# A change to a kernel

A Trainium2 kernel in raw Bass. Each change is traced through the code before it is run; then its result is given, and at the end why.

## The inputs

From the reference program:

~~~python
kernel_name = 'mk_conv_preact_d2_conv_nchw64_c01b0d'
~~~

The reference program's inputs, by name, type and shape:

~~~text
x: float32 [4, 64, 256, 256]
L0_conv_w_hidden: float32 [384, 64]
L0_conv_b_hidden: float32 [384]
L0_conv_w_dw: float32 [384, 3, 3]
L0_conv_b_dw: float32 [384]
L0_conv_w_proj: float32 [64, 128]
L0_conv_b_proj: float32 [64]
L0_conv_ln_w: float32 [128]
L0_conv_ln_b: float32 [128]
L1_conv_w_reduce: float32 [64, 64]
L1_conv_b_reduce: float32 [64]
L1_conv_bn_gamma: float32 [64]
L1_conv_bn_beta: float32 [64]
L1_conv_w_span: float32 [9, 64]
L1_conv_b_span: float32 [9]
L1_conv_w_conv2: float32 [64, 64, 3, 3]
L1_conv_b_conv2: float32 [64]
~~~

## The kernel

This version passes the check below. Parts that the changes do not touch are left out, as marked.

~~~python
from contextlib import ExitStack
import numpy as np
import concourse.bass as bass
from concourse import mybir
ALU = mybir.AluOpType
ACT = mybir.ActivationFunctionType
AX_X = mybir.AxisListType.X
F32 = mybir.dt.float32
F16 = mybir.dt.float16
BF16 = mybir.dt.bfloat16
EXP_AND_LN = 6
RMAX = bass.bass_isa.ReduceOp.max
# ... lines 13 to 17 left out
R = 8
# ... lines 19 to 30 left out
def build_program(nc, A, NI, S):
# ... lines 32 to 42 left out
    with ExitStack() as ctx:
        def sb(name, shape, dt=F32):
            return ctx.enter_context(nc.sbuf_tensor(name, shape, dt))
        def sem(name):
            return ctx.enter_context(nc.semaphore(name))
# ... lines 48 to 77 left out
        with ExitStack() as ph:
            def tsb(name, shape, dt=F32):
                return ph.enter_context(nc.sbuf_tensor(name, shape, dt))
# ... lines 81 to 103 left out
            stored = ph.enter_context(nc.semaphore("zeros_stored"))
# ... lines 105 to 116 left out
            def _(sp):
# ... lines 118 to 121 left out
                with nc.allow_non_contiguous_dma(reason="short rows of the transforms, once"):
                    for part in range(2):
                        for half in range(2):
                            for to, of, n in ((0, 2 * half, 2), (2, 4 + 30 * half, 30)):
                                lo, src = C * part + 32 * half + to, C * part + of
                                sp.dma_start(dft[C * half:C * half + C, part, to:to + n],
# ... lines 128 to 149 left out
                sp.dma_start(y1[:, 0:R, :], zrow[:, 0:R, :]).then_inc(stored, 16)
                n = 16
                for r0 in range(R + ROWS, Y1R, 18):
                    k = min(18, Y1R - r0)
                    sp.dma_start(y1[:, r0:r0 + k, :], zrow[:, 0:k, :]).then_inc(stored, 16)
                    n += 16
                sp.wait_ge(stored, n)
# ... lines 157 to 167 left out
            def _(v):
# ... lines 169 to 182 left out
                then(v.scalar_tensor_tensor(idft[:], idft[:], own_sign[:, 0:1], idft_other[:], ALU.mult, ALU.add))
                then(v.tensor_tensor(sums[:], dft[:, 0, 0:2], dft[:, 1, 0:2], ALU.add))
# ... lines 185 to 189 left out
                then(v.tensor_tensor(b_proj[:], b_proj[:], y_shift[:], ALU.add))
# ... lines 191 to 193 left out
                then(v.tensor_tensor(btap[:], btap[:], bd[:], ALU.add))
# ... lines 195 to 219 left out
                for n, to in enumerate((hid_lo, hid_bias_top)):
                    then(v.tensor_scalar(hid_tmp[:], hid_b[:], row_sel[:, 2 * n + 1:2 * n + 2], None, ALU.mult))
                    then(v.scalar_tensor_tensor(to[C:P], hid_b_hi[C:P], row_sel[C:P, 2 * n:2 * n + 1], hid_tmp[C:P],
                                                ALU.mult, ALU.add))
# ... lines 224 to 238 left out
                then(v.scalar_tensor_tensor(btap[:], b_hi[:], b_sel[:, 0:1], btap[:], ALU.mult, ALU.add))
                then(v.tensor_copy(w_lo_one[C:P, 1, :], btap[C:P]))
        def group_norm_params(blk_sems, v, layer, mv, tmp, i0, i1, averages):
# ... lines 242 to 249 left out
            then(v.tensor_tensor(tmp[:, 1, :], tmp[:, 0, :], var, ALU.add))
# ... lines 251 to 256 left out
            v.tensor_scalar(tmp[:, 2, :], tmp[:, 2, :], 0.0, GN_EPS, ALU.max, ALU.add).then_inc(asked, 1)
# ... lines 258 to 315 left out
        with ExitStack() as ph:
            def tsb(name, shape, dt=F32):
                return ph.enter_context(nc.sbuf_tensor(name, shape, dt))
            def tsem(name):
                return ph.enter_context(nc.semaphore(name))
# ... lines 321 to 420 left out
            def _(sp):
# ... lines 422 to 428 left out
                def store(row, b):
                    for h in range(2):
                        sp.dma_start(y1[:, bass.ds(row, R), 2 * GCOL * h:2 * GCOL * h + 2 * GCOL],
                                     ys[b][C * h:C * h + C]).then_inc(y_stored[b], 16)
# ... lines 433 to 436 left out
                def body(i, first, stats, image, last):
                    if stats:
# ... lines 439 to 441 left out
                        else:
                            row, read = sp.snap(row), sp.snap(i + 0)
                            sp.wait_ge(xs_read, read)
                            load_stats(row)
                    for b in range(2):
                        if not (last and b == 1):
                            of, halves_before = i * 2 * R + (b + 2) * R, i * 4 + 2 * b + 2
                            if not first:
                                of, halves_before = sp.snap(of), sp.snap(halves_before)
                            sp.wait_ge(xn_made, halves_before)
                            load(of, b)
                        if not (first and b == 0):
                            to, of_res, pairs_before = i * 2 * R + b * R, i * 2 * R + (b + 1) * R + 1, i * 4 + 2 * b
                            if not first:
                                to, of_res, pairs_before = sp.snap(to), sp.snap(of_res), sp.snap(pairs_before)
                            sp.wait_ge(pair_ready, pairs_before)
                            load_res(of_res, 1 - b)
                            store(to, 1 - b)
# ... lines 460 to 466 left out
                store(NS * R, 1)
# ... lines 468 to 472 left out
            def _(pool):
# ... lines 474 to 485 left out
                def imaginary(i, k, any_before):
# ... lines 487 to 492 left out
                    nc.gpsimd.tensor_tensor(u[:], u[:], u_im[:], ALU.add).then_inc(u_step, 1)
# ... lines 494 to 742 left out
            def _(v):
# ... lines 744 to 792 left out
                def taps(i, k, n0, n1):
                    v_out = by_column(v_s[k % 4][:])
                    for n in range(n0, n1):
# ... lines 796 to 801 left out
                        v.scalar_tensor_tensor(v_out, hidden_v[:, 1 + dc:GCOL + 1 + dc, 1 + dr:R + 1 + dr], tap_w[:, t:t + 1],
                                               v_out, ALU.mult, ALU.add).then_inc(v_tapped, 1)
                def means(i, k):
                    v.wait_ge(u_step, i * 8 + k)
                    v.tensor_reduce(u_mean[:], u[:].rearrange("p (t c) -> p t c", t=4), AX_X, ALU.add).then_inc(u_summed, 1)
                    v.wait_ge(u_summed, i * 8 + k)
                    v.tensor_scalar(u_mean[:], u_mean[:], 1.0 / P, None, ALU.mult).then_inc(means_ready, 1)
                def finish(i, k):
# ... lines 810 to 821 left out
                    v.scalar_tensor_tensor(out, b_var[:].rearrange("p (c r) -> p r c", r=R), b_proj[:, 0:1],
                                           x_res[sb_][:, :, GCOL * m:GCOL * m + GCOL], ALU.add, ALU.add).then_inc(fin_read, 1)
                    v.wait_ge(fin_read, done)
                    v.tensor_tensor(out, out, t_n[:].rearrange("p (c r) -> p r c", r=R), ALU.add).then_inc(fin_step, 1)
# ... lines 826 to 838 left out
                def next_means(image):
# ... lines 840 to 843 left out
                    then(v.tensor_tensor(tmp[:, 1, :], tmp[:, 0, :], var, ALU.add))
                    v.tensor_copy(tmp[:, 0, :], mean).then_inc(gn_asked, 1)
                def next_variance(image):
# ... lines 847 to 852 left out
                    v.tensor_scalar(tmp[:, 2, :], tmp[:, 2, :], 0.0, GN_EPS, ALU.max, ALU.add).then_inc(gn_asked, 1)
                def next_params(image):
# ... lines 855 to 857 left out
                    then(v.tensor_scalar(g_root[:, 2:3], g_root[:, 2:3], -0.5, 1.5, ALU.mult, ALU.add))
# ... lines 859 to 914 left out
        with ExitStack() as ph:
            def tsb(name, shape, dt=F32):
                return ph.enter_context(nc.sbuf_tensor(name, shape, dt))
            def tsem(name):
                return ph.enter_context(nc.semaphore(name))
# ... lines 920 to 940 left out
            def _(sp):
# ... lines 942 to 944 left out
                def load(i, b, first):
                    rows = [(i * 4 + b) * R + (R + 4 * h) for h in range(2)]
                    if not first:
                        rows = [sp.snap(row) for row in rows]
# ... lines 949 to 991 left out
            def _(v):
# ... lines 993 to 1019 left out
                then(v.tensor_tensor(rmv[:, :, 0], rmv[:, :, 0], const[:], ALU.add))
                then(v.tensor_scalar(rmv[:, :, 0], rmv[:, :, 0], vecs[:, 0:1], None, ALU.add))
                then(v.tensor_tensor(const[:], rmv[:, :, 0], rmv[:, :, 0], ALU.mult))
                then(v.tensor_tensor(rmv[:, :, 1], rmv[:, :, 1], const[:], ALU.add))
                then(v.tensor_reduce(acc[:, 0:2], rmv[:].rearrange("p i k -> p k i"), AX_X, ALU.add))
                v.tensor_copy(acc[:, 2:4], acc[:, 0:2]).then_inc(asked, 1)
                v.wait_ge(answered, 4)
                then(v.tensor_scalar(acc[:, 4:6], bank[1][:, 0:2], 1.0 / NI, None, ALU.mult))
                then(v.tensor_tensor(acc[:, 6:7], acc[:, 4:5], acc[:, 4:5], ALU.mult))
                then(v.tensor_tensor(acc[:, 7:8], acc[:, 5:6], acc[:, 6:7], ALU.subtract))
                v.tensor_scalar(acc[:, 7:8], acc[:, 7:8], 0.0, BN_EPS, ALU.max, ALU.add).then_inc(asked, 1)
                v.wait_ge(answered, 5)
                then(v.reciprocal(acc[:, 7:8], acc[:, 7:8]))
                then(v.tensor_tensor(bn_alpha[:], acc[:, 7:8], vecs[:, 1:2], ALU.mult))
                then(v.tensor_tensor(acc[:, 6:7], vecs[:, 0:1], acc[:, 4:5], ALU.subtract))
                then(v.scalar_tensor_tensor(bn_shift[:], acc[:, 6:7], bn_alpha[:, 0:1], vecs[:, 2:3], ALU.mult, ALU.add))
                for kind, src in ((0, gn_scale), (4, gn_bias)):
                    for i in range(NI):
                        lo = S * i + 1
                        then(v.tensor_copy(tab1[:, lo:lo + S, kind:kind + 4],
                                           src[:, 1:2, i:i + 1].to_broadcast([P, S, 4])))
                    nxt = tab1[C:P, 0:S * (NI - 1) + 1:S, :] if NI > 1 else tab1[C:P, 0:1, :]
                    for col in (1, 3):
                        then(v.tensor_copy(nxt[:, :, kind + col], src[C:P, 1, :]))
                    then(v.memset(tab1[C:P, S:NS + 1:S, kind + 2:kind + 3], 0.0))
                    then(v.memset(tab1[0:C, S:NS + 1:S, kind + 3:kind + 4], 0.0))
        with ExitStack() as ph:
            def tsb(name, shape, dt=F32):
                return ph.enter_context(nc.sbuf_tensor(name, shape, dt))
            def tsem(name):
                return ph.enter_context(nc.semaphore(name))
            xa = [tsb(f"xa{b}", [P, 4, W]) for b in range(2)]
            xb = [tsb(f"xb{b}", [P, 5, W]) for b in range(4)]
            x_mid = [tsb(f"x_mid{b}", [P, 4, WP]) for b in range(4)]
            x_up = [tsb(f"x_up{b}", [P, 4, WP]) for b in range(2)]
            x_down = [tsb(f"x_down{b}", [P, 4, WP]) for b in range(2)]
            par = [tsb(f"par1_{b}", [P, 10]) for b in range(4)]
            rn = tsb("rn", [P, 1024])
            prod = [tsb(f"prod{k}", [P, 1024]) for k in range(9)]
            part_sum = tsb("part_sum", [P, 1024])
            ab = tsb("ab", [P, 1024])
            z = [tsb(f"z{b}", [P, 5, WP]) for b in range(2)]
            ab2 = [tsb(f"ab2_{b}", [P, 1024]) for b in range(2)]
            res = [tsb(f"res{b}", [P, 1024]) for b in range(2)]
            k_parts = tsb("k_parts", [P, 3, 256], BF16)
            kern_parts = [tsb(f"kern_parts{b}", [P, 512], BF16) for b in range(4)]
            sel = tsb("sel", [P, 9, P], BF16)
            sel_f = tsb("sel_f", [P, 9, P])
            span_w = tsb("span_w", [P, 32])
            span_b = tsb("span_b", [P, 1])
            conv_w = tsb("conv_w", [P, 6, P])
            conv_b = tsb("conv_b", [P, 1])
            neg_b = tsb("neg_b", [P, 1])
            w_loaded = tsem("w1_loaded")
            xa_loaded = [tsem(f"xa_loaded{b}") for b in range(2)]
            xb_loaded = [tsem(f"xb_loaded{b}") for b in range(4)]
            zeroed = tsem("zeroed1")
            par_ready = tsem("par1_ready")
            mid_normed = tsem("mid_normed")
            up_normed = tsem("up_normed")
            down_normed = tsem("down_normed")
            r_done = tsem("r_done")
            rn_ready = tsem("rn_ready")
            kern_made = tsem("kern_made")
            high_made = tsem("high_made")
            rest_made = tsem("rest_made")
            second_made = tsem("second_made")
            third_made = tsem("third_made")
            parts_stored = tsem("parts_stored")
            parts_stacked = [tsem(f"parts_stacked{b}") for b in range(2)]
            sel_ready = tsem("sel_ready")
            kern_done = tsem("kern_done")
            prod_ready = tsem("prod_ready")
            pool_step = tsem("pool_step")
            x_step = tsem("x_step")
            exp_step = tsem("exp_step")
            log_ready = tsem("log_ready")
            z_written = tsem("z_written")
            row_copied = tsem("row_copied")
            z_ready = tsem("z_ready")
            conv_done = [tsem(f"conv_done{h}") for h in range(2)]
            exp2_step = tsem("exp2_step")
            log2_ready = tsem("log2_ready")
            resid_added = [tsem(f"resid_added{h}") for h in range(2)]
            out_ready = tsem("out_ready")
            out_stored = [tsem(f"out_stored{b}") for b in range(2)]
            blk = ph.enter_context(nc.Block())
            b_kern = (bank_pair[0], bank_pair[1])
            b_x = bank_pair[2]
            b_c = (bank[6], bank[7])
            b_r = bank[7]
            k_rest = bank[7][:, 256:512]
            flat = lambda t: t[:].rearrange("p a b -> p (a b)")
            by_half = lambda t: t.rearrange("p (w f) -> p w f", w=2)
            by_row = lambda t: t.rearrange("p (r w) -> p r w", w=W)
            NB1 = N1 // 4
            def run1(eng, body):
                body(0, True)
                if NB1 > 1:
                    with eng.Fori(1, NB1) as i:
                        body(i, False)
            @blk.sync
            def _(sp):
                def load_a(r, r1, b):
                    sp.dma_start(xa[b % 2][0:C], y1_by_parity[:, 1, bass.ds(r, 4), :]).then_inc(xa_loaded[b % 2], 16)
                    sp.dma_start(xa[b % 2][C:P], y1_by_parity[:, 0, bass.ds(r1, 4), :]).then_inc(xa_loaded[b % 2], 16)
                def load_b(r, b):
                    sp.dma_start(xb[b][C:P], y1_by_parity[:, 1, bass.ds(r, 5), :]).then_inc(xb_loaded[b], 16)
                    sp.dma_start(xb[b][0:C], y1_by_parity[:, 0, bass.ds(r, 5), :]).then_inc(xb_loaded[b], 16)
                def store(r, b):
                    for h in range(2):
                        sp.dma_start(out_by_parity[:, h, bass.ds(r, 4), :], by_row(res[b][C * h:C * h + C]))\
                            .then_inc(out_stored[b], 16)
                def stack_parts(made, b):
                    sp.wait_ge(third_made, made)
                    sp.dma_start(k_stack[b % 2].rearrange("q j p f -> (q j) p f"), k_parts[:]).then_inc(parts_stored, 16)
                def stack_back(h, b):
                    for p in range(3):
                        sp.dma_start(by_half(kern_parts[b][C * h + 18 * p:C * h + 18 * p + 18]),
                                     k_stack[b % 2, 2 * h:2 * h + 2, 0:18, p, :].rearrange("w j f -> j w f")).then_inc(parts_stacked[b % 2], 16)
                def body(i, first):
# ... lines 1141 to 1160 stand in the diff
                sp.wait_ge(zeroed, 2)
                for p in range(3):
                    for h in range(2):
                        sp.dma_start(sel_f[C * h + 18 * p:C * h + 18 * p + 18], A["sel"][0:18]).then_inc(w_loaded, 16)
                for dst, name in ((conv_w[:], "conv_w"), (conv_b[:], "conv_b"), (span_w[:], "span_w")):
                    sp.dma_start(dst, A[name][:, 0:32] if name == "span_w" else A[name]).then_inc(w_loaded, 16)
                for q in range(4):
                    sp.dma_start(span_b[32 * q:32 * q + 18], A["span_b"][0:18]).then_inc(w_loaded, 16)
                for u in range(2):
                    load_a(4 * u, 4 * u + 1, u)
                    load_b(4 * u, u)
                stack_parts(1, 0)
                sp.wait_ge(parts_stored, 16)
                for h in range(2):
                    stack_back(h, 0)
                run1(sp, body)
                for b in range(2):
                    sp.wait_ge(out_stored[b], 32 * ((N1 - 2 - b) // 2))
                for b in range(2):
                    sp.wait_ge(parts_stacked[b], 96 * (N1 // 2 + 1 - b))
                sp.wait_ge(xa_loaded[0], 32 * (N1 // 2 + 1))
                sp.wait_ge(xa_loaded[1], 32 * (N1 // 2 + 1))
                sp.wait_ge(xb_loaded[0], 32 * (N1 // 4 + 1))
                sp.wait_ge(xb_loaded[1], 32 * (N1 // 4 + 1))
            @blk.gpsimd
            def _(pool):
                for t in x_mid + x_up + x_down + z:
                    last = nc.gpsimd.memset(t[:], 0.0)
                last.then_inc(zeroed, 1)
                for t in kern_parts + [sel_f, span_b]:
                    last = nc.gpsimd.memset(t[:], 0.0)
                last.then_inc(zeroed, 1)
# ... lines 1193 to 1203 stand in the diff
                                pool.wait_ge(x_step, i * 8 + 2 * k)
                            if n:
# ... lines 1206 to 1211 stand in the diff
                def select(n, b, j):
                    for h in range(2):
                        px = slice(C * h, C * h + C)
                        last = pe.matmul(b_kern[j % 2][:, h, :], sel[px, n, :], kern_parts[b][px, :], start=True, stop=True)
                    last.then_inc(kern_done, 1)
                def r_product(b, h):
                    pe.matmul(b_r[:], wr[:], x_mid[b][:, 2 * h:2 * h + 2, 1:W + 1], start=True, stop=True).then_inc(r_done, 1)
                def weights():
                    for q in range(4):
                        last = pe.matmul(b_r[32 * q:32 * q + 32, 0:256], span_w[:], rn[:, 256 * q:256 * q + 256],
                                         start=True, stop=True)
                    last.then_inc(kern_made, 1)
                def conv(b, h, products):
                    for n in products:
                        j, dc = n // 3, n % 3
                        last = pe.matmul(b_c[h][:], conv_w[:, n, :], z[b][:, 2 * h + j:2 * h + j + 2, dc:dc + W],
                                         start=n == 0, stop=n == 5)
                    if n == 5:
                        last.then_inc(conv_done[h], 1)
                def body(i, first):
                    for k in range(4):
                        b = k % 2
                        any_1, any_2 = not (first and k < 1), not (first and k < 2)
                        for n in range(2, 9):
                            pe.wait_ge(prod_ready, i * 36 + (9 * k + n - 1))
                            select(n, k, 9 * k + n)
                            if n == 3 and any_2:
                                conv(b, 0, (4, 5))
                                pe.wait_ge(third_made, i * 4 + (k + 2))
                                conv(b, 1, (0,))
                            if n == 4 and any_2:
                                conv(b, 1, (1, 2, 3))
                            if n == 6 and any_2:
                                conv(b, 1, (4, 5))
                            if n == 7 and any_1:
                                pe.wait_ge(z_ready, i * 4 + k)
                                if any_2:
                                    pe.wait_ge(resid_added[0], i * 4 + (k - 1))
                                conv(1 - b, 0, (0,))
                        pe.wait_ge(mid_normed, i * 4 + (k + 3))
                        if any_2:
                            pe.wait_ge(resid_added[1], i * 4 + (k - 1))
                        else:
                            pe.wait_ge(third_made, i * 4 + (k + 2))
                        r_product((k + 2) % 4, 0)
                        if any_1:
                            conv(1 - b, 0, (1,))
                        pe.wait_ge(prod_ready, i * 36 + (9 * k + 8))
                        pe.wait_ge(parts_stacked[(k + 1) % 2], i * 192 + (48 * (k + 1 - (k + 1) % 2) + 96))
                        select(0, (k + 1) % 4, 9 * k + 9)
                        pe.wait_ge(rn_ready, i * 8 + (2 * k + 5))
                        r_product((k + 2) % 4, 1)
                        pe.wait_ge(prod_ready, i * 36 + (9 * k + 9))
                        select(1, (k + 1) % 4, 9 * k + 10)
                        if any_1:
                            conv(1 - b, 0, (2,))
                        pe.wait_ge(rn_ready, i * 8 + (2 * k + 6))
                        weights()
                        if any_1:
                            conv(1 - b, 0, (3,))
                pe.wait_ge(w_loaded, 16 * 13)
                pe.wait_ge(sel_ready, 1)
                for u in range(2):
                    pe.wait_ge(mid_normed, u + 1)
                    if u:
                        pe.wait_ge(third_made, u)
                    r_product(u, 0)
                    pe.wait_ge(rn_ready, 2 * u + 1)
                    r_product(u, 1)
                    pe.wait_ge(rn_ready, 2 * u + 2)
                    weights()
                pe.wait_ge(parts_stacked[0], 96)
                select(0, 0, 0)
                select(1, 0, 1)
                run1(pe, body)
            @blk.scalar
            def _(act):
                def params(u, b):
                    act.copy(par[b][:], tab1[:, bass.ds(u, 1), :].rearrange("p a k -> p (a k)")).then_inc(par_ready, 1)
                def norm(u, b, src, s0, dst, col):
                    p = par[b]
                    act.activation(dst[:, 0:3, 1:W + 1], src[:, s0:s0 + 3, :], ACT.Identity,
                                   bias=p[:, 4:5], scale=p[:, 0:1])
                    return act.activation(dst[:, 3, 1:W + 1], src[:, s0 + 3, :], ACT.Identity,
                                          bias=p[:, 4 + col:5 + col], scale=p[:, col:col + 1])
                def norm_mid(u, b, before):
                    act.wait_ge(xa_loaded[b % 2], (u - b % 2) * 16 + 32)
                    act.wait_ge(par_ready, u + 1)
                    if before:
                        act.wait_ge(prod_ready, (u - 3) * 9)
                    norm(u, b, xa[b % 2], 0, x_mid[b], 1).then_inc(mid_normed, 1)
                def norm_up(u, b):
                    act.wait_ge(xb_loaded[b], (u - b) * 8 + 32)
                    if not isinstance(u, int) or u >= 2:
                        act.wait_ge(prod_ready, (u - 2) * 9 + 3)
                    norm(u, b, xb[b], 0, x_up[b % 2], 2).then_inc(up_normed, 1)
                def norm_down(u, b):
                    if not isinstance(u, int) or u >= 2:
                        act.wait_ge(prod_ready, (u - 1) * 9)
                    norm(u, b, xb[b], 1, x_down[b % 2], 3).then_inc(down_normed, 1)
                def z_abs(i, k, any_before):
                    act.wait_ge(x_step, i * 8 + 2 * k)
                    if any_before:
                        act.wait_ge(z_written, i * 4 + (k - 1))
                    act.activation(ab[:], flat(b_x), ACT.Abs).then_inc(exp_step, 1)
                def z_exp(i, k):
                    act.wait_ge(exp_step, i * 8 + (2 * k - 1))
                    act.activation(ab[:], ab[:], ACT.Exp, scale=-1.0).then_inc(exp_step, 1)
                def z_log(i, k):
                    act.wait_ge(exp_step, i * 8 + 2 * k)
                    act.activation(ab[:], ab[:], ACT.Ln, bias=1.0).then_inc(log_ready, 1)
                def edge_rows(i, k):
                    b, masks = (k - 1) % 2, par[(k - 1) % 4][:, 8:10]
                    act.wait_ge(z_written, i * 4 + k)
                    act.activation(z[1 - b][:, 0, 1:W + 1], z[b][:, 4, 1:W + 1], ACT.Copy, scale=masks[:, 0:1]).then_inc(row_copied, 1)
                    act.wait_ge(row_copied, i * 4 + k)
                    act.activation(z[b][:, 4, 1:W + 1], z[b][:, 4, 1:W + 1], ACT.Copy, scale=masks[:, 1:2]).then_inc(z_ready, 1)
                def bn_relu(u, h):
                    act.wait_ge(r_done, u * 2 + (h + 1))
                    if h == 0 and not (isinstance(u, int) and u == 0):
                        act.wait_ge(kern_made, u + 0)
                    act.activation(rn[:, 512 * h:512 * h + 512], b_r[:], ACT.Relu, bias=bn_shift[:, 0:1],
                                   scale=bn_alpha[:, 0:1]).then_inc(rn_ready, 1)
                def high_parts(u, before):
                    act.wait_ge(kern_made, u + 1)
                    if before:
                        act.wait_ge(parts_stored, u * 16)
                    act.activation(k_parts[:, 0, :], b_r[:, 0:256], ACT.Identity, bias=span_b[:, 0:1]).then_inc(high_made, 1)
                def second_parts(u):
                    act.wait_ge(rest_made, u + 1)
                    act.copy(k_parts[:, 1, :], k_rest).then_inc(second_made, 1)
# ... lines 1343 to 1349 stand in the diff
                    act.activation(ab2[b][:], ab2[b][:], ACT.Exp, scale=-1.0).then_inc(exp2_step, 1)
                def conv_log(v, b):
                    act.wait_ge(exp2_step, v * 3 + 3)
                    act.activation(ab2[b][:], ab2[b][:], ACT.Ln, bias=1.0).then_inc(log2_ready, 1)
                def body(i, first):
                    for k in range(4):
                        any_1, any_2 = not (first and k < 1), not (first and k < 2)
                        u1, b1 = i * 4 + (k + 1), (k + 1) % 4
                        u2, b2 = i * 4 + (k + 2), (k + 2) % 4
                        v, bv = i * 4 + (k - 2), k % 2
                        second_parts(u1)
                        norm_up(u1, b1)
                        if any_1:
                            z_abs(i, k, any_2)
                            z_exp(i, k)
                        if any_2:
                            conv_abs(v, bv, 0, not (first and k < 4))
                        if any_1:
                            z_log(i, k)
                        params(u2, b2)
                        norm_mid(u2, b2, not (first and k < 2))
                        if any_1:
                            edge_rows(i, k)
                        if any_2:
                            conv_abs(v, bv, 1, False)
                            conv_exp(v, bv)
                        bn_relu(u2, 0)
                        norm_down(u1, b1)
                        bn_relu(u2, 1)
                        if any_2:
                            conv_log(v, bv)
                        high_parts(u2, True)
                act.add_instruction(mybir.InstLoadActFuncSet(name=nc.get_next_instruction_name(),
                                                             act_func_set_id=EXP_AND_LN, engine=mybir.EngineType.Activation, ins=[], outs=[]))
                act.wait_ge(zeroed, 2)
                act.wait_ge(w_loaded, 16 * 13)
                params(0, 0)
                params(1, 1)
                norm_mid(0, 0, False)
                norm_mid(1, 1, False)
                norm_up(0, 0)
                norm_down(0, 0)
                for u in range(2):
                    bn_relu(u, 0)
                    bn_relu(u, 1)
                    high_parts(u, u > 0)
                    if u == 0:
                        second_parts(u)
                run1(act, body)
            @blk.vector
            def _(v):
                def add_to_x(of):
                    v.tensor_tensor(flat(b_x), flat(b_x), of[:], ALU.add).then_inc(x_step, 1)
                def z_finish(i, k, any_before):
                    b = (k - 1) % 2
                    v.wait_ge(log_ready, i * 4 + k)
                    if any_before:
                        v.wait_ge(conv_done[0], i * 4 + (k - 1))
                    if not (isinstance(i, int) and k < 3):
                        v.wait_ge(conv_done[1], i * 4 + (k - 2))
                    v.scalar_tensor_tensor(z[b][:, 1:5, 1:W + 1], by_row(flat(b_x)), 0.0, by_row(ab[:]),
                                           ALU.max, ALU.add).then_inc(z_written, 1)
                def rest(u):
                    v.wait_ge(high_made, u + 1)
                    if not (isinstance(u, int) and u == 0):
                        v.wait_ge(third_made, u + 0)
                    v.scalar_tensor_tensor(k_rest, b_r[:, 0:256], span_b[:, 0:1], k_parts[:, 0, :], ALU.add, ALU.subtract)\
                        .then_inc(rest_made, 1)
                def third_parts(u):
                    v.wait_ge(second_made, u + 1)
                    v.tensor_tensor(k_parts[:, 2, :], k_rest, k_parts[:, 1, :], ALU.subtract).then_inc(third_made, 1)
                def residual(i, k, age, h):
                    b, rb = (k - age) % 2, (k - age) % 4
                    strip = i * 4 + (k - age)
                    part = slice(512 * h, 512 * h + 512)
                    if h:
                        v.wait_ge(exp2_step, i * 12 + (3 * (k - age) + 2))
                    else:
                        v.wait_ge(exp2_step, i * 12 + (3 * (k - age) + 1))
                        if not (isinstance(i, int) and k - age < 2):
                            v.wait_ge(out_stored[b], (strip - 2 - b) * 16 + 32)
                    v.wait_ge(xb_loaded[rb], (strip - rb) * 8 + 32)
                    v.scalar_tensor_tensor(res[b][:, part], b_c[h][:], neg_b[:, 0:1], flat(xb[rb])[:, part],
                                           ALU.max, ALU.add).then_inc(resid_added[h], 1)
                def body(i, first):
                    for k in range(4):
                        b = k % 2
                        any_1, any_2 = not (first and k < 1), not (first and k < 2)
                        for n, (dr, dc) in enumerate(TAPS):
# ... lines 1439 to 1446 left out
                            to = flat(b_x) if n == 7 else prod[n][:]
                            v.tensor_tensor(by_row(to), by_row(flat(b_kern[(9 * k + n) % 2])), src[:, :, 1 + dc:1 + dc + W],
# ... lines 1449 to 1597 left out
~~~

## The check

Each version is built for the chip and then run in the instruction-level simulator with its race detector on. The run must end, and the outputs must be finite and agree with the reference within bounds. A version can fail by a data race, a semaphore race, a deadlock, NaN or inf, wrong values, a read of memory that it has not written, or a refusal by the build. The simulator fills memory that was never written with NaN and refuses most reads of bytes that still belong to an earlier tile. The race detector takes semaphore waits and drains, with what follows from them, as order. Queue order serves between TensorE's matmuls and transposes, except in the row-tile case below; on another engine it does not order a compute instruction's write after an earlier compute instruction's read, whatever the distance. It also counts as data races, when nothing orders them, two engines on one PSUM bank and 32-partition quadrant, reads included; two matmuls from different row tiles of one tiling mode into one bank and quadrant; and two Pool instructions in which different Q7 cores both read or both write the same 16 partitions, the cores being counted from each operand's start partition. A wait on an engine's compute instruction covers its earlier compute instructions. Most reads of SBUF or PSUM bytes last written under another tensor's name are refused, padding included.

## Change 1, to the kernel above

~~~diff
--- before.py
+++ after.py
@@ -1141,20 +1141,20 @@
                     for k in range(4):
                         to, of, of_a, of_a1 = (i * 16 + n for n in (4 * (k - 3), 4 * (k + 2), 4 * (k + 2), 4 * (k + 2) + 1))
                         normed_before, made, given = i * 4 + (k + 1), i * 4 + (k + 2), i * 4 + (k - 1)
-                        given_out, stored = i * 4 + (k - 2), i * 64 + 16 * (k + 2)
+                        given_out16, stored = i * 64 + 16 * (k - 2), i * 64 + 16 * (k + 2)
                         if not first:
                             to, of, of_a, of_a1 = (sp.snap(n) for n in (to, of, of_a, of_a1))
                             normed_before, made, given = (sp.snap(n) for n in (normed_before, made, given))
-                            given_out, stored = sp.snap(given_out), sp.snap(stored)
+                            given_out16, stored = sp.snap(given_out16), sp.snap(stored)
                         sp.wait_ge(mid_normed, normed_before)
                         load_a(of_a, of_a1, k % 2)
                         stack_parts(made, k + 1)
-                        if not (first and k < 3):
-                            sp.wait_ge(out_ready, given_out)
-                            store(to, (k + 1) % 2)
                         sp.wait_ge(parts_stored, stored)
                         for h in range(2):
                             stack_back(h, (k + 1) % 4)
+                        if not (first and k < 3):
+                            sp.wait_ge(out_ready, given_out16)
+                            store(to, (k + 1) % 2)
                         if not (first and k < 2):
                             sp.wait_ge(resid_added[1], given)
                         load_b(of, (k + 2) % 4)
@@ -1193,11 +1193,9 @@
                 def body(i, first):
                     for k in range(4):
                         if not (first and k < 3):
-                            b = (k - 3) % 2
                             pool.wait_ge(resid_added[0], i * 4 + (k - 2))
                             pool.wait_ge(resid_added[1], i * 4 + (k - 2))
                             pool.wait_ge(log2_ready, i * 4 + (k - 2))
-                            nc.gpsimd.tensor_tensor(res[b][:], res[b][:], ab2[b][:], ALU.add).then_inc(out_ready, 1)
                         for n in range(6):
                             pool.wait_ge(prod_ready, i * 36 + (9 * k + n + 2))
                             if n == 0 and not (first and k == 0):
@@ -1206,6 +1204,9 @@
                                 pool.wait_ge(pool_step, i * 24 + (6 * k + n))
                             nc.gpsimd.tensor_tensor(part_sum[:], prod[0][:] if n == 0 else part_sum[:], prod[n + 1][:], ALU.add)\
                                 .then_inc(pool_step, 1)
+                            if n == 0 and not (first and k < 3):
+                                b = (k - 3) % 2
+                                nc.gpsimd.dma_start(res[b][:], ab2[b][:], accum_op=ALU.add).then_inc(out_ready, 16)
                 run1(pool, body)
             @blk.tensor
             def _(pe):
@@ -1343,7 +1344,7 @@
                 def conv_abs(v, b, h, ring_used):
                     act.wait_ge(conv_done[h], v + 1)
                     if ring_used:
-                        act.wait_ge(out_ready, v - 1)
+                        act.wait_ge(out_ready, v * 16 - 16)
                     act.activation(ab2[b][:, 512 * h:512 * h + 512], b_c[h][:], ACT.Abs, bias=conv_b[:, 0:1]).then_inc(exp2_step, 1)
                 def conv_exp(v, b):
                     act.wait_ge(exp2_step, v * 3 + 2)
~~~

### Trace

1. The diff, hunk by hunk.
 - SP body: `given_out` becomes `given_out16 = i * 64 + 16 * (k - 2)`. The `out_ready` wait and `store` move below `stack_back`.
 - Pool body: the `tensor_tensor` on `res[b]` and `ab2[b]` goes. Its three waits stay. After the n == 0 add there is now `nc.gpsimd.dma_start(res[b][:], ab2[b][:], accum_op=ALU.add).then_inc(out_ready, 16)`.
 - ACT `conv_abs`: the wait becomes `v * 16 - 16`.

2. Counts. Pool in body K issues the DMA for strip K-3, so strip n leaves in body n+3 and `out_ready` reaches 16(n+1) once strips 0..n are all done. SP at first trip k=3 waits 16, which is strip 0. At i=1, k=0 it waits 64-32=32, strip 1. ACT at v=2 waits 16, strip 0, the last user of `ab2[0]`. At v=7 it waits 96, strips up to 5. The arithmetic agrees, last trip included: the last body covers strip N1-4, as the closing wait on `out_stored` does. Lines 1449 to 1597 are left out; no verdict rests on them for the tail.

3. Is the operand legal? An accumulating DMA belongs to the GpSimd queue, and both sides are [128, 1024] fp32 in SBUF with dim 0 as partitions. No cast occurs and the destination names each element once. This closes on legality.

4. Are the DMA's data ordered? `res[b]` is written by both `residual` halves, and Pool waits `resid_added[0]` and `resid_added[1]` at i*4+(k-2), which is strip+1. `ab2[b]` is final after `conv_log`, and Pool waits `log2_ready`. Those waits precede the n == 0 add and the DMA on the same sequencer. The next writer of `res[b]` waits `out_stored[b]`, whose stores follow SP's `out_ready` wait. The next writer of `ab2[b]` is `conv_abs`, which waits `out_ready`. The counts would order these, provided a count of 16(n+1) can be met in only one way.

5. Does moving the store free `stack_back` from a needed order? `stack_back(h, (k + 1) % 4)` overwrites kernels of strip k-3, whose last select is in PE body k-3. SP has passed `third_made` at 4i+k+2, which follows `second_made`, `high_made` and `kern_made` for strip k+1, and that comes from `weights()` in PE body k-1. PE runs in order, so the selects are finished. `k_stack` halves are covered likewise: PE waits `parts_stacked` for strip k-1 in body k-2, before that same `weights()`. No fault here.

6. Is there a deadlock? SP at body K waits for strip K-3, whose DMA needs prod_ready 9K+2 and the earlier strip's x_step. The products of strip K need kernels stacked in SP body K-1, already issued. `conv_abs` in body K waits strip K-4, issued in Pool body K-1. No cycle is printed.

7. The new question: can the DMAs for strips n and n+1 be in flight together on the single `out_ready`? Formerly each increment came from a Pool instruction, +1. Now each is a DMA's 16. The Trainium skill's page on DMA says a semaphore counts up to sixteen engines finishing independently, that two DMAs in flight sharing one semaphore let a wait pass early, and that one queue gives no completion order. So DMA n+1 must be issued after something has seen DMA n complete. The only observers are SP's wait and `conv_abs`.

8. Test through ACT, with n=0. DMA 1 leaves in Pool body 4, after the first add, which needs prod_ready >= 9*4+2=38. The observer of DMA 0 is `conv_abs(v=2, h=0)` in ACT body 4. Its first line is `act.wait_ge(conv_done[h], v + 1)`, which needs `conv_done[0]` at 3. That comes from PE body 4 at n == 3, `conv(b, 0, (4, 5))`, after PE itself waited prod_ready 38. So the observation comes after the product Pool needs, and that product cannot follow the observation. ACT's wait gives no order.

9. Test through SP, same n. SP body 3 waits `out_ready` 16 after `stack_back` for strip 4. After that wait it issues the store of strip 0 and `load_b` for strip 5, then body 4 with `load_a` for strip 6. Pool's DMA 1 needs products 0 and 1 of strip 4, x_step 8 for strip 3, `resid_added` and `log2_ready` of strip 1.
 - Strip 4's kernels were stacked in SP body 3 before the wait. Its `xa` and `xb` came in SP body 2.
 - `conv_log(v=1)` is in ACT body 3, whose latest load is `norm_mid` of strip 5, `load_a` at the start of SP body 3, again before the wait.
 - `residual` of strip 1 does not wait `out_stored[1]`, there being no earlier strip of its parity, and waits `xb[1]`, long loaded.
 - The store of strip 0 is awaited by `residual` of strip 2, which itself needs `exp2_step` from `conv_abs(2)`, after prod_ready 38.
 Nothing needed by DMA 1 follows SP's wait.

10. Does Vector itself wait early in body 4 on something behind an observer? `third_parts(5)` needs `second_parts(5)`, the first ACT line of body 4, ahead of `norm_up(5)`. `z_finish` needs `z_log`, which stands after `conv_abs`, so it cannot precede tap 1. Lines 1439 to 1446 are left out, but a wait there on either would contradict step 8 or close a cycle. Pool itself never waits on `out_ready`.

11. At steady state, n=5: SP and ACT wait 96 while DMA 6 may already add its own 16 to the same semaphore. A count of 96 can be met by part of DMA 5 with part of DMA 6. Other overlapping streams of the kernel, such as `out_stored`, `parts_stacked`, `xb_loaded`, are split by parity or slot, while `out_ready` is single.

12. Weighing. Legality, data order by counts, the moved store and progress all close. The shared `out_ready` remains: its increments from consecutive DMAs are unordered with the waits. The early release of `res[b]` to the store and of `ab2[b]` to `conv_abs` would be its consequence. The forecast is a semaphore race. The doubt is whether the detector treats two DMAs of one Pool queue as ordered.

Verdict before the run: it fails with a semaphore race (chance of passing: 20 in 100).

### Result

The version failed with a semaphore race.

~~~text
SemaphoreRace: Pool (I-20709) increments semaphore 211:out_ready from 16 to 32 and is not ordered after SP (I-20369)'s wait for it >= 16, which can be met by Pool (I-20672) (incremented it to 16) and also by this update: on hardware the wait may pass after either.
~~~

## Trying a fix

Step 7 named this fault: I-20709, strip 1's DMA, can raise `out_ready` from 16 to 32 beside I-20672, strip 0's. Pool must see each earlier DMA complete before issuing the next; one wait there serves both SP (I-20369) and `conv_abs`, without splitting the semaphore.

~~~diff
--- before.py
+++ after.py
@@ -1207,4 +1207,6 @@
                             if n == 0 and not (first and k < 3):
                                 b = (k - 3) % 2
+                                if not first:
+                                    pool.wait_ge(out_ready, i * 64 + 16 * (k - 3))
                                 nc.gpsimd.dma_start(res[b][:], ab2[b][:], accum_op=ALU.add).then_inc(out_ready, 16)
                 run1(pool, body)
~~~

At i=1, k=0 Pool waits 16 before strip 1's DMA; later strip n waits 16n. Each increment then follows those that SP's and `conv_abs`'s waits counted, which makes it safe for both. The first trip issues only strip 0 and needs no wait. The awaited DMA was issued one body earlier and waits for nothing later, so no deadlock arises. A fault hidden behind the first message, in the moved store or the left-out lines, is the remaining risk, and a small one. Chance of passing: 87 in 100.

The patched version passed the check.

The run confirms that one wait on Pool ends the reported race and that no second fault shows in this check; the patched version was not run on a chip. It cures the fault, since a full count is now reached in one way. It gives up the overlap of consecutive accumulating DMAs, and Pool's later adds stand behind the wait. The other place is `out_ready` itself, split by parity like `out_stored`: strip n+2's DMA already follows both waits on strip n's, through `log2_ready` for `conv_abs` and through `out_stored` and `resid_added` for SP.

## Why change 1 failed

The deciding rule is the detector's: where each increment is a DMA's 16, one that a wait did not count must be ordered after that wait, or after the increments that it counted. The Trainium skill's DMA page agrees: two DMAs in flight on one semaphore let a wait pass early. Before the change each increment was a single +1 from a Pool instruction. A chip could store `res[b]` or overwrite `ab2[b]` before the add has landed; not run.

The trace in hindsight. The forecast was right. Steps 7 to 9 decided it: one semaphore, two DMAs possibly in flight, and neither SP's nor ACT's wait standing before the later DMA.

Step 4's "The counts would order these" was conditional and left for step 7. Step 10 leaned partly on left-out lines but argued from `third_parts` and `z_finish`, which wait for ACT's `second_parts` and `z_log`; the calls of those two on ACT are printed. Step 11's 96 recounts: strip 5 is the sixth DMA, 16*6.

The result settles step 12's doubt for this wait: the increments of these two DMAs from the Pool queue are not taken as ordered. The patched version keeps the moved store and the DMA's operands, which steps 3, 5 and 6 closed.

To carry over. When a compute instruction's increment is replaced by a DMA's, check whether the next DMA on the same semaphore can be issued before some wait that counts the previous one but not the next has seen the previous one complete; if so, order the next DMA after each such wait or after the previous DMA's full count, for example by a wait on the issuing engine, or give each buffer slot its own semaphore, with the slot's next DMA ordered in the same way against its last one.
